# A change to a kernel

A Trainium2 kernel in raw Bass. Each change is traced through the code before it is run; then its result is given, and at the end why.

## The inputs

The reference program's inputs, by name, type and shape:

~~~text
x: float32 [32, 256, 128]
adj: float32 [32, 256, 256]
L0_gnn_epsilon: float32 []
L0_gnn_W1: float32 [128, 512]
L0_gnn_b1: float32 [512]
L0_gnn_rms_weight: float32 [512]
L0_gnn_W2: float32 [512, 128]
L0_gnn_b2: float32 [128]
L0_ffn_W_gat: float32 [128, 16]
L0_ffn_att_src: float32 [4, 4]
L0_ffn_att_dst: float32 [4, 4]
L0_ffn_b_gat: float32 [16]
L0_ffn_ln_gamma: float32 [16]
L0_ffn_ln_beta: float32 [16]
L0_ffn_W1: float32 [4, 128, 256]
L0_ffn_b1: float32 [4, 256]
L0_ffn_W2: float32 [4, 256, 128]
L0_ffn_b2: float32 [4, 128]
L0_ffn_edge_index: int32 [2, 524288]
~~~

## The kernel

This version passes the check below. Parts that the changes do not touch are left out, as marked.

~~~python
from contextlib import ExitStack
import concourse.bass as bass
from concourse import mybir
P = 128
GRAPHS, NODES, D = 32, 256, 128
H = 512
M = GRAPHS * NODES
TILES = M // P
EXPERTS, HEADS, F = 4, 4, 256
HK = HEADS * EXPERTS
EDGES = 524288
ECOLS = EDGES // P
ETILES = ECOLS + TILES
QUARTER = ECOLS // 4
ROW = 2 * HEADS + HK
OWN = M // P
# ... lines 17 to 21 left out
FULL_B, MID_B, KEEP_MID, KEEP_HIGH, OWNED = 3, 6, 64, 16, 384
MERGED = P * FULL_B + KEEP_MID + KEEP_HIGH + OWN
CHUNKS = OWNED // P
BATCH = 16
# ... lines 26 to 31 left out
LOW = -1e30
HC = H // P
FC = EXPERTS * F // P
GROUP, PAIR = 2 * P, 2
ARENA = 8 * OWNED * 2 + OWNED * ROW + 12 * OWNED
GROUPS = M // GROUP
KEPT = GROUPS // 4
EO = EXPERTS * D
PARTS = 4
PART_OWNERS, PART_TILES = P // PARTS, TILES // PARTS
BLOCK = 2
# ... lines 43 to 48 stand in the diff
          We1, be1, We2, be2, edges, out):
    fp32, i32, bf16 = mybir.dt.float32, mybir.dt.int32, mybir.dt.bfloat16
    ALU, ACT, AX = mybir.AluOpType, mybir.ActivationFunctionType, mybir.AxisListType
    ctx = ExitStack()
    with ctx:
        def sb(name, shape, dt=fp32):
            return ctx.enter_context(nc.sbuf_tensor("sb_" + name, shape, dt))
# ... lines 56 to 59 left out
        table = nc.dram_tensor("table", [M + 1, ROW], fp32, kind="Internal").ap()
        state = nc.dram_tensor("state", [M + 1, ROW], fp32, kind="Internal").ap()
        ident = sb("ident", [P, P])
        ones = sb("ones", [P, P])
        lower = sb("lower", [P, P])
        epsI = sb("epsI", [P, 4 * P])
        eps_c = sb("eps_c", [P, 1])
        w1 = sb("w1", [P, H])
# ... lines 68 to 74 stand in the diff
        bgat_r = sb("bgat_r", [P, HK])
        lng_r = sb("lng_r", [P, HK])
        lnb_r = sb("lnb_r", [P, HK])
# ... lines 78 to 86 stand in the diff
        lists = nc.dram_tensor("lists", [P * LIST, 1], i32, kind="Internal").ap()
        arena = sb("arena", [P, ARENA])
        def region(at):
# ... lines 90 to 136 left out
        marks = take([4, OWNED + 1])
        hot = [take([CHUNKS, OWN, BATCH], bf16) for _ in range(2)]
# ... lines 139 to 154 left out
        eo_back = [take([BLOCK_TILES, EO])] + [region(rows_at + k * CHUNKS * PART_OWNERS * ROW)([BLOCK_TILES, EO]) for k in range(PARTS - 1)]
# ... lines 156 to 182 left out
        chosen = epsI.rearrange("p (g c) -> p g c", g=PARTS)
# ... lines 184 to 207 left out
        agg = [late[:, k * part_words:(k + 1) * part_words].rearrange("p (t c) -> p t c", c=ROW) for k in range(2)]
        odd = [late[0:OWN, odd_at + k * part_words:odd_at + (k + 1) * part_words].rearrange("p (t c) -> p t c", c=ROW) for k in range(2)]
# ... lines 210 to 232 left out
        by_head = [iota_lo.rearrange("p a b -> p (a b)").bitcast(fp32)[:, k * OWNED:(k + 1) * OWNED] for k in range(2)]
        slow = [m[:, :].bitcast(fp32)[:, 0:TILES // 2 * ROW].rearrange("p (t c) -> p t c", c=ROW) for m in (far_lo, far_hi)]
# ... lines 235 to 237 left out
        sc = sb("sc", [P, TILES, EXPERTS])
        gates = sb("gates", [P, TILES, EXPERTS])
        ps_four = pb("four", [P, 4, 512])
        bank_T = ps_four[:, 0, :]
        bank_A = ps_four[:, 1, :]
        bank_O = ps_four[:, 2, :]
        bank_S = ps_four[:, 3, :]
        ps_H = pb("H", [P, 2, HC, NODES])
        ps_T = bank_T[:, :].rearrange("p (m n) -> p m n", m=2)
        ps_A, ps_Q = bank_A[:, 0:NODES], bank_A[:, NODES:NODES + 2]
        ps_O = bank_O[:, 0:2 * D].rearrange("p (u d) -> p u d", u=2)
        ps_B = bank_O[:, 2 * D:2 * D + 2 * ROW]
        ps_F = bank_O[:, 0:TILES]
        ps_R, ps_X = bank_S[:, 0:NODES], bank_S[:, NODES:2 * NODES]
# ... lines 252 to 258 stand in the diff
                 "idx_in_psum", "idx_done", "far_taken", "last_loaded", "terms_in_psum", "terms_ready",
                 "exp_in", "exp_done", "back_ready", "back_in_psum", "weights_back", "maxima_back", "vals_made",
                 "hots_built", "hi_ready", "rem_ready", "mid_ready", "lo_ready", "agg_in_psum", "agg_out",
                 "odd_moved", "diff_ready", "total_in_psum", "redo_ready",
                 "xn_ready", "adjT_in_psum", "adjT_ready", "aggT_in_psum", "aggT_ready", "h_in_psum",
                 "sq_ready", "ss_in_psum", "u_ready", "s_ready", "o_in_psum", "x1_ready", "x2n_ready",
# ... lines 265 to 274 stand in the diff
        tb_stored = [sem(f"tb_stored{p}") for p in range(2)]
        src_in, dst_in, state_in, row_stored = ([sem(f"{n}{p}") for p in range(2)]
# ... lines 277 to 280 left out
        eo_loaded = [sem(f"eo_loaded{k}") for k in range(PARTS)]
        rows_in = [sem(f"rows_in{g}") for g in range(PARTS)]
        odd_moved = [sem(f"odd_moved{g}") for g in range(PARTS)]
# ... lines 284 to 291 left out
        COUNTED_BEFORE, COUNT_STEPS = 58, 14
# ... lines 293 to 302 left out
        def some(eng, semaphore, value, most=GRAPHS):
            if not isinstance(value, int):
                eng.wait_ge(semaphore, value)
            elif value > 0:
                eng.wait_ge(semaphore, value if most is None else min(value, most))
# ... lines 308 to 310 left out
            return (i - p) // 2 if isinstance(i, int) else (i - p) >> 1
        def batch_rows(k):
# ... lines 313 to 318 stand in the diff
        others_bank = [bank_T[:, 0:D], bank_A[:, 0:D]] + [h[:, 0:D] for h in halfH]
        assert len(others) == len(others_bank)
        block = ctx.enter_context(nc.Block())
        @block.sync
        def _(sp):
            for c in range(4):
                for k, m in enumerate((src, dst)):
                    sp.dma_start(m[:, c * QUARTER:(c + 1) * QUARTER],
                                 edges[k, :].rearrange("(p c) -> p c", p=P)[:, c * QUARTER:(c + 1) * QUARTER]).then_inc(quarter_loaded[c], 16)
            n = 0
            for to, of in (
# ... lines 330 to 341 stand in the diff
                (bgat_r[:, :], b_gat[None, :].to_broadcast([P, HK])),
                (lng_r[:, :], ln_g[None, :].to_broadcast([P, HK])),
                (lnb_r[:, :], ln_b[None, :].to_broadcast([P, HK])),
            ):
                with nc.allow_non_contiguous_dma(reason="small constants"):
                    sp.dma_start(to, of).then_inc(s["weights"], 16)
                n += 1
            assert n == 16
            def step(i, p):
                q = 1 - p
                if on(i, -2):
                    some(sp, x_loaded[p], 16 * half(i + 2, p), None)
                    sp.dma_start(xs[:, bass.ds(2 * (i + 2), 2), :], x_t[bass.ds(i + 2, 1), :, :, :][0]).then_inc(x_loaded[p], 16)
                if on(i, -1):
                    some(sp, s["adjT_in_psum"], i)
# ... lines 357 to 365 left out
            sp.dma_start(last_node[:, :], table[M - 1:M, :].to_broadcast([P, ROW])).then_inc(s["last_loaded"], 16)
# ... lines 367 to 372 left out
            def load(b):
                k = SLOT_OF[b]
                if turns(b) > 1:
                    sp.wait_ge(s["combined"], max(n for n in range(b) if SLOT_OF[n] == k) + 1)
                if k:
                    sp.wait_ge(s["agg_in_psum"], 2 * k)
                sp.dma_start(eo_back[k][:, :, :].rearrange("p (g k) c -> p g (k c)", g=BLOCK), out_b[b, :, :, :]).then_inc(eo_loaded[k], 16)
# ... lines 380 to 397 left out
            def rstore(g, n, signal):
                sp.dma_start(out_t[bass.ds(g, n), :, :, :].rearrange("g q u d -> q g u d"),
                             xs[:, bass.ds(PAIR * g, PAIR * n), :].rearrange("q (g u) d -> q g u d", g=n)).then_inc(signal, 16)
            loaded = 1
            for b in range(BLOCKS):
# ... lines 403 to 406 left out
                sp.wait_ge(s["combined"], b + 1)
                rstore(BLOCK * b, BLOCK, out_stored[1])
            assert loaded == BLOCKS
            for g in range(KEPT_TILES // PAIR):
                sp.wait_ge(s["combined"], BLOCKS + g + 1)
                rstore(GROUPS - KEPT + g, 1, out_stored[1])
            for g in range(KEPT - KEPT_TILES // PAIR):
                sp.wait_ge(s["others_combined"], PAIR * (g + 1))
                rstore(GROUPS - KEPT + KEPT_TILES // PAIR + g, 1, out_stored[0])
            sp.wait_ge(out_stored[0], 16 * (KEPT - KEPT_TILES // PAIR))
            sp.wait_ge(out_stored[1], 16 * (BLOCKS + KEPT_TILES // PAIR))
# ... lines 418 to 421 left out
        def _(pool):
            pool.memset(ident[:, :], 0.0).then_inc(s["const_a"], 1)
            pool.memset(ones[:, :], 1.0).then_inc(s["const_a"], 1)
            pool.wait_ge(s["const_a"], 2)
            pool.affine_select(out=ident[:, :], in_=ident[:, :], compare_op=ALU.not_equal, fill=1.0,
                               base=0, pattern=[[-1, P]], channel_multiplier=1).then_inc(s["pool_const"], 1)
            pool.affine_select(out=lower[:, :], in_=ones[:, :], compare_op=ALU.is_gt, fill=0.0,
                               base=0, pattern=[[-1, P]], channel_multiplier=1).then_inc(s["pool_const"], 1)
            pool.memset(zrow[:, :], 0.0).then_inc(s["zero_done"], 1)
            pool.memset(st0[:, 0:HEADS], LOW).then_inc(s["zero_done"], 1)
            pool.memset(st0[:, HEADS:ROW], 0.0).then_inc(s["zero_done"], 1)
            pool.iota(iota_lo[:, :, :], pattern=[[1, P], [0, FB]], base=0, channel_multiplier=0, allow_small_or_imprecise_dtypes=True).then_inc(s["iotas"], 1)
            pool.iota(iota_own[:, :], pattern=[[1, OWN]], base=0, channel_multiplier=0, allow_small_or_imprecise_dtypes=True).then_inc(s["iotas"], 1)
            pool.iota(owner_mid[:, :], pattern=[[-2, P]], base=-2 * (K_REAL // OWN) - 1, channel_multiplier=0, allow_small_or_imprecise_dtypes=True).then_inc(s["iotas"], 1)
            pool.iota(owner_low[:, :], pattern=[[0, 1]], base=K_REAL << 13, channel_multiplier=OWN << 13).then_inc(s["iotas"], 1)
            pool.iota(list_base[:, :], pattern=[[2 * LIST, P]], base=FOUND, channel_multiplier=0, allow_small_or_imprecise_dtypes=True).then_inc(s["iotas"], 1)
            pool.iota(self_keys[:, :], pattern=[[1 << 13, OWN]], base=(K_REAL << 13) + M - 1, channel_multiplier=OWN << 13).then_inc(s["iotas"], 1)
# ... lines 439 to 461 left out
            with pool.If(again > 0):
                pool.wait_ge(s["sorted_over"], 1)
                pool.iota(srcs[:, ECOLS:ETILES], pattern=[[P, TILES]], base=0, channel_multiplier=1).then_inc(s["iota_done"], 1)
                pool.iota(dsts[:, ECOLS:ETILES], pattern=[[P, TILES]], base=0, channel_multiplier=1).then_inc(s["iota_done"], 1)
# ... lines 466 to 485 left out
        def _(pe):
            pe.wait_ge(s["pool_const"], 2)
            pe.wait_ge(s["weights"], 16 * 16)
            def step(i, p):
# ... lines 490 to 509 left out
                if on(i, 1):
                    pe.wait_ge(s["aggT_ready"], i)
                    some(pe, s["u_ready"], i - 2)
                    for c in range(HC):
                        last = nc.tensor.matmul(ps_H[:, q, c, :], w1[:, c * P:(c + 1) * P], aggT[:, q, :], start=True, stop=True)
                    last.then_inc(s["h_in_psum"], 1)
                if on(i, 0):
                    pe.wait_ge(s["xn_ready"], i + 1)
                    pe.wait_ge(s["adjT_ready"], i + 1)
                    some(pe, s["aggT_ready"], i)
                    some(pe, s["ms_ready"], i + 3, None)
                    for mt in range(2):
                        last = nc.tensor.matmul(ps_A, xn[:, p, mt, :], adjT[:, p, mt, :],
                                                start=(mt == 0), stop=(mt == 1))
                    last.then_inc(s["aggT_in_psum"], 1)
                if on(i, 3):
# ... lines 526 to 536 stand in the diff
                    some(pe, s["x2nT_ready"], i - 4)
                    some(pe, s["rb_ready"], i - 2)
                    for u in range(2):
                        last = nc.tensor.matmul(ps_R[:, u * P:(u + 1) * P], root[:, 2 + u:3 + u].to_broadcast([P, P]),
                                                ident[:, :], start=True, stop=True)
                    last.then_inc(s["rb_in_psum"], 1)
                if on(i, 4):
                    pe.wait_ge(s["x2n_ready"], i - 3)
                    some(pe, s["x2nT_ready"], i - 4)
                    for u in range(2):
                        last = nc.tensor.transpose(ps_X[:, u * P:(u + 1) * P], x2n[:, p, u, :], ident[:, :])
                    last.then_inc(s["x2nT_in_psum"], 1)
                if on(i, 1):
                    pe.wait_ge(s["sq_ready"], i)
                    some(pe, s["ms_ready"], i + 3, None)
                    some(pe, s["aggT_ready"], i + 1)
                    for u in range(2):
                        for c in range(HC):
# ... lines 555 to 557 left out
                if isinstance(i, int) and i == COUNT_STEPS:
# ... lines 559 to 561 left out
                    nc.tensor.matmul(windows_bank, above[:, :], ident[:, :], start=True, stop=False)
                    nc.tensor.matmul(windows_bank, ones[0:1, :], list_base[:, :], start=False, stop=True).then_inc(s["above_in_psum"], 1)
            pe.wait_ge(s["iotas"], 6)
            piped(pe, step, COUNT_STEPS + 2)
            obank = [bank_T[:, :], bank_A[:, :]]
            def experts(g, p, outs):
                more = not isinstance(g, int) or g < GROUPS
                for k in range(PAIR):
                    if more:
                        for e in (2 * k, 2 * k + 1):
                            some(pe, s["hh_ready"], 4 * g + e - 3, None)
                            for c in range(2):
                                last = nc.tensor.matmul(halfH[e][:, c * GROUP:(c + 1) * GROUP], we1[:, e, c * P:(c + 1) * P],
                                                        x2nT[:, bass.ds(g * GROUP, GROUP)], start=True, stop=True)
                            last.then_inc(s["hh_in_psum"], 1)
# ... lines 577 to 584 stand in the diff
                        last.then_inc(s["eo_in_psum"], 1)
            def chunk_idx(c):
# ... lines 587 to 589 left out
                for k in range(2):
                    last = nc.tensor.transpose(idx_bank[c % 2][:, k * P:(k + 1) * P], turned[:, k, c * P:(c + 1) * P], ident[:, :])
                last.then_inc(s["idx_in_psum"], 1)
            pe.wait_ge(s["be2_ready"], 1)
            experts(0, 0, False)
            experts(1, 1, True)
            for first, past, c in IDX_AFTER:
                with pe.Fori(first, past) as j:
# ... lines 598 to 618 left out
            nc.tensor.matmul(bank_S[:, 0:1], ones[:, :], count[:, 3:4], start=True, stop=True).then_inc(s["total_in_psum"], 1)
            pe.wait_ge(s["redo_ready"], 1)
            again = pe.value_load(redo[0:1, 0:1], min_val=0, max_val=1)
            with pe.If(again > 0):
                def edge_tile(t, p, j):
                    pe.wait_ge(s["dstf_ready"], t + 1)
                    pe.wait_ge(src_in[p], 16 * j + 16)
                    nc.tensor.matmul(bank_T[:, 0:P], dstf[:, 0:1].to_broadcast([P, P]), ident[:, :], start=True, stop=True)
                    for h in range(HEADS):
                        last = nc.tensor.matmul(halfH[0][:, h * P:(h + 1) * P], srow[:, h:h + 1].to_broadcast([P, P]),
                                                ident[:, :], start=True, stop=True)
                    last.then_inc(s["as_in_psum"], 1)
                    pe.wait_ge(s["vals_ready"], t + 1)
                    nc.tensor.matmul(bank_S[:, 0:ACC], eq[:, :], vals[:, :], start=True, stop=True).then_inc(s["sum_in_psum"], 1)
                with pe.Fori(0, ETILES // 2) as j:
                    edge_tile(2 * j, 0, j)
                    edge_tile(2 * j + 1, 1, j)
# ... lines 636 to 649 stand in the diff
                    pe.wait_ge(s["by_head_ready"], 2 * g + k + 1)
# ... lines 651 to 656 stand in the diff
                        last = nc.tensor.transpose(obank[k][:, c * P:(c + 1) * P], soft[:, k, c * P:(c + 1) * P], ident[:, :])
                    last.then_inc(s["back_in_psum"], 1)
                for k in (2 * g, 2 * g + 1):
# ... lines 660 to 673 stand in the diff
                for e in range(EXPERTS):
                    nc.tensor.matmul(others_bank[n], ident[:, :], of[:, e * D:(e + 1) * D], start=(e == 0), stop=False)
                nc.tensor.matmul(others_bank[n], ident[:, :], xs[:, t, :], start=False, stop=True).then_inc(s["others_in_psum"], 1)
        @block.scalar
        def _(act):
            for c in range(4):
# ... lines 680 to 682 left out
                nc.scalar.activation(counted, valid[:, c, :], ACT.Identity, accum_out=valid_n[:, c:c + 1]).then_inc(s["valid_counted"], 1)
            act.wait_ge(s["owners_ready"], 1)
            act.wait_ge(s["iotas"], 6)
            def count_above(first, past):
                for o in range(first, past):
                    if o:
                        act.wait_ge(s["above_counted"], o)
                    nc.scalar.activation(sign_out, owner, ACT.Sign, bias=owner_mid[:, o:o + 1], scale=2.0,
# ... lines 691 to 697 left out
            def step(i, p):
# ... lines 699 to 705 left out
                if on(i, 0):
                    act.wait_ge(s["aggT_in_psum"], i + 1)
                    some(act, s["h_in_psum"], i - 1)
                    nc.scalar.activation(aggT[:, p, :], ps_A, ACT.Identity).then_inc(s["aggT_ready"], 1)
                if on(i, 2):
# ... lines 711 to 713 left out
                    nc.scalar.activation(rb[:, :], ps_R, ACT.Identity).then_inc(s["rb_ready"], 1)
                if on(i, 4):
# ... lines 716 to 718 left out
                    nc.scalar.activation(x2nT[:, bass.ds((i - 4) * NODES, NODES)], ps_X,
                                         ACT.Identity).then_inc(s["x2nT_ready"], 1)
# ... lines 721 to 726 left out
                if isinstance(i, int) and 0 <= i < COUNT_STEPS:
                    each = (P - COUNTED_BEFORE) // COUNT_STEPS
                    count_above(COUNTED_BEFORE + i * each, COUNTED_BEFORE + (i + 1) * each)
                if isinstance(i, int) and i == COUNT_STEPS:
                    act.wait_ge(s["above_in_psum"], 1)
                    nc.scalar.activation(window_at[:, :], windows_bank, ACT.Identity, scale=0.5).then_inc(s["windows_ready"], 1)
            piped(act, step, COUNT_STEPS + 2)
            obank = [bank_T[:, :], bank_A[:, :]]
            def evacuate(g, k, to):
                act.wait_ge(s["eo_in_psum"], PAIR * g + k + 1)
                nc.scalar.activation(to(g, k), obank[k], ACT.Identity).then_inc(s["eo_used"], 1)
# ... lines 738 to 741 left out
            def experts(g, p, to):
                some(act, s["eo_in_psum"], 2 * g - 2, None)
                for e in range(EXPERTS):
                    act.wait_ge(s["hh_in_psum"], 4 * g + e + 1)
                    for c in range(2):
                        last = nc.scalar.activation(hh[p][:, 2 * e + c, :], halfH[e][:, c * GROUP:(c + 1) * GROUP], ACT.Gelu,
                                                    bias=be1_c[:, 2 * e + c:2 * e + c + 1])
# ... lines 749 to 770 left out
                    nc.scalar.activation(small[:, 4:6, :], small[:, 2:4, :], ACT.Exp).then_inc(s["ee_ready"], 1)
            for p in range(2):
                act.wait_ge(eo_stored[p], 16 * (GROUPS - KEPT) // 2)
# ... lines 774 to 783 stand in the diff
            def mid(k):
                act.wait_ge(s["rem_ready"], k + 1)
                nc.scalar.activation(parts[k % 2][:, :, :, 1, :], batch_rows(k), ACT.Identity).then_inc(s["mid_ready"], 1)
            def back(g, k, first, signal):
# ... lines 788 to 800 stand in the diff
                back(g, 0, HEADS, "weights_back")
                act.wait_ge(s["maxima_back"], g + 1)
                act.wait_ge(s["vals_made"], g + 1)
                hi(2 * g)
# ... lines 805 to 810 stand in the diff
                    mark(g + 1)
                act.wait_ge(s["merge_in"], g + 1)
                nc.scalar.activation(agg[g % 2][:, :, 0:HEADS], agg[g % 2][:, :, 0:HEADS], ACT.Exp)
# ... lines 814 to 819 stand in the diff
                for e in range(EXPERTS):
                    at = slice(e * D, (e + 1) * D)
                    last = nc.scalar.activation(of[:, at], of[:, at], ACT.Identity, scale=gates[:, t, e:e + 1])
                last.then_inc(s["gated"], 1)
            def keep_sum(n):
                act.wait_ge(s["others_in_psum"], n + 1)
                nc.scalar.activation(xs[:, others[n][1], :], others_bank[n], ACT.Identity).then_inc(s["others_combined"], 1)
# ... lines 827 to 834 left out
        def _(dve):
# ... lines 836 to 857 left out
            def top(sources, outs, passes):
                for n in range(passes):
                    marks = []
# ... lines 861 to 864 left out
                    for x_, o, mark in zip(sources, outs, marks):
                        dve.wait_ge(s["sorted_"], mark)
# ... lines 867 to 891 left out
            def link1(ins):
                setup[0] += 1
                ins.then_inc(s["setup_chain"], 1)
                dve.wait_ge(s["setup_chain"], setup[0])
            dve.wait_ge(s["weights"], 16 * 16)
            dve.wait_ge(s["pool_const"], 2)
            link1(V.memset(epsI[:, :], 0.0))
            for k in (0, 3):
                link1(V.tensor_scalar(epsI[:, k * P:(k + 1) * P], ident[:, :], eps_c[:, 0:1], None, ALU.mult))
            for k in range(2):
                link1(V.tensor_tensor(watt[:, k, :], wcat[:, 2 * HEADS:ROW], att_r[:, k, :], ALU.mult))
# ... lines 903 to 913 stand in the diff
            def mean_var(k, n, src, stats, mvs):
                for u in range(2):
# ... lines 916 to 922 left out
            def rsqrt(name, v, y, w, scratch, count, fillers=()):
                n, fillers = [0], list(fillers)
                def chain(ins):
                    n[0] += 1
                    ins.then_inc(s[name], 1)
                    if fillers:
                        fillers.pop(0)()
# ... lines 930 to 944 left out
            def step(i, p):
                q = 1 - p
                peeled = isinstance(i, int)
                if on(i, 0):
# ... lines 949 to 951 left out
                    V.tensor_tensor(adjT[:, p, :, :].rearrange("p a b -> p (a b)"), bank_T[:, :], epsI[:, :], ALU.add).then_inc(s["adjT_ready"], 1)
                if on(i, -1):
                    if peeled:
                        dve.wait_ge(s["ln1_mv"], i + 2)
# ... lines 956 to 970 left out
                if on(i, -2):
# ... lines 972 to 975 left out
                    def aggregate():
                        alone(dve)
                        dve.wait_ge(s["ln1_stats"], i + 3)
                        V.bn_aggr(mv[:, p, 0, :], st[:, 0, :])
                    fillers += [load_stats,
                                lambda: V.bn_stats(st[:, 1, :], tiles(i + 2)[1]).then_inc(s["ln1_stats"], 1)]
                if on(i, -2):
                    fillers += [aggregate, lambda: V.bn_aggr(mv[:, p, 1, :], st[:, 1, :]).then_inc(s["ln1_mv"], 1)]
# ... lines 984 to 1005 left out
                if on(i, 3):
                    xg = xs[:, bass.ds(2 * (i - 3), 2), :]
                    dve.wait_ge(s["o_in_psum"], i - 2)
                    V.tensor_tensor(xg, xg, ps_O, ALU.add).then_inc(s["x1_ready"], 1)
# ... lines 1010 to 1042 left out
            for c in range(CHUNKS):
# ... lines 1044 to 1053 left out
                V.tensor_tensor(index[:, at], index[:, at].bitcast(i32), tmp[:, at], ALU.add).then_inc(s["own_ready"], 1)
# ... lines 1055 to 1060 left out
            V.reduce_sum(count[:, 0:1], empty, AX.X).then_inc(s["marks_made"], 1)
# ... lines 1062 to 1073 left out
            def hot_block(b, k):
# ... lines 1075 to 1077 left out
                V.tensor_tensor(hot_hi[k], far_hi[:, bass.ds(b * FB, FB)].unsqueeze(1).to_broadcast([P, OWN, FB]),
                                iota_lo[:, 0:OWN, :], ALU.is_equal).then_inc(s["hot_built"], 1)
# ... lines 1080 to 1092 left out
            V.tensor_scalar(count[:, 3:4], count[:, 3:4], float(OWN - OWNED), None, ALU.add).then_inc(s["diff_ready"], 1)
# ... lines 1094 to 1097 left out
            V.tensor_scalar(redo[:, :], bank_S[:, 0:1], 0.5, None, ALU.is_gt).then_inc(s["redo_ready"], 1)
# ... lines 1099 to 1108 left out
            with dve.If(again > 0):
# ... lines 1110 to 1117 left out
                dve.wait_ge(s["iota_done"], 2)
                LINKS = 11
                def edge_tile(t, p, j):
                    k = [0]
                    def chain(ins):
                        k[0] += 1
                        ins.then_inc(s["edge_chain"], 1)
                        dve.wait_ge(s["edge_chain"], LINKS * t + k[0])
# ... lines 1126 to 1131 left out
                    V.tensor_scalar(eq[:, :], bank_T[:, 0:P], dstf[:, 0:1], None, ALU.is_equal).then_inc(s["eq_ready"], 1)
# ... lines 1133 to 1144 left out
                    V.tensor_tensor(small[:, 3, :], strow[:, 0:HEADS], newrow[:, 0:HEADS], ALU.subtract).then_inc(s["mnew_ready"], 1)
# ... lines 1146 to 1151 left out
                    V.tensor_tensor(vals[:, HEADS:ACC].rearrange("p (h k) -> p h k", h=HEADS),
                                    srow[:, 2 * HEADS:ROW].rearrange("p (h k) -> p h k", h=HEADS),
                                    small[:, 4, :].unsqueeze(2).to_broadcast([P, HEADS, EXPERTS]), ALU.mult).then_inc(s["vals_ready"], 1)
# ... lines 1155 to 1184 left out
            def weights(g):
                dve.wait_ge(s["marks_ready"], g + 1)
# ... lines 1187 to 1195 left out
                V.tensor_tensor(a_s, a_s, w0, ALU.add)
                slink(V.tensor_tensor(w1_, w1_, w0, ALU.add))
                V.scalar_tensor_tensor(a_s, a_s, 0.2, a_s, ALU.mult, ALU.max)
                slink(V.scalar_tensor_tensor(w1_, w1_, 0.2, w1_, ALU.mult, ALU.max))
                V.tensor_tensor(a_s, a_s, w1_, ALU.subtract).then_inc(s["exp_in"], 1)
                V.tensor_tensor(a_d, w1_, self_x, ALU.mult).then_inc(s["back_ready"], 1)
            def values(g):
                dve.wait_ge(s["weights_back"], g + 1)
                for h in range(HEADS):
                    at = slice(2 * HEADS + h * EXPERTS, 2 * HEADS + (h + 1) * EXPERTS)
                    last = V.tensor_tensor(rows[:, g, :, :, at], rows[:, g, :, :, at],
                                           rows[:, g, :, :, HEADS + h].unsqueeze(3).to_broadcast([P, CHUNKS, PART_OWNERS, EXPERTS]), ALU.mult)
                last.then_inc(s["vals_made"], 1)
            def remainder(k):
                dve.wait_ge(s["hi_ready"], k + 1)
                V.tensor_tensor(batch_rows(k), batch_rows(k), parts[k % 2][:, :, :, 0, :], ALU.subtract).then_inc(s["rem_ready"], 1)
            def lowest(k):
                dve.wait_ge(s["mid_ready"], k + 1)
# ... lines 1214 to 1224 stand in the diff
                new_m, fe, NH = part_tiles(a_dst, g), part_tiles(far_e, g), [P, PART_TILES, HEADS]
                dve.wait_ge(odd_moved[g], 16)
                dve.wait_ge(s["agg_out"], 2 * g + 2)
                slink(V.tensor_tensor(new_m, old_m, fe, ALU.max))
                V.tensor_tensor(old_m, old_m, new_m, ALU.subtract)
                V.tensor_tensor(fe, fe, new_m, ALU.subtract).then_inc(s["merge_in"], 1)
                dve.wait_ge(s["merge_exp"], g + 1)
                V.tensor_tensor(den_n, den_n, old_m, ALU.mult)
                slink(V.tensor_tensor(fe, fe, part_tiles(far, g).unsqueeze(2).to_broadcast(NH), ALU.mult))
                for h in range(HEADS):
                    at = slice(h * EXPERTS, (h + 1) * EXPERTS)
                    V.tensor_tensor(acc_n[:, :, at], acc_n[:, :, at], old_m[:, :, h].unsqueeze(2).to_broadcast([P, PART_TILES, EXPERTS]), ALU.mult)
                    last = V.tensor_tensor(gf[:, :, at], fe[:, :, h].unsqueeze(2).to_broadcast([P, PART_TILES, EXPERTS]),
                                           far_h[:, at].unsqueeze(1).to_broadcast([P, PART_TILES, EXPERTS]), ALU.mult)
                slink(last)
                slink(V.tensor_tensor(den_n, den_n, fe, ALU.add))
                slink(V.tensor_tensor(acc_n, acc_n, gf[:, :, :], ALU.add))
                whole = agg[g % 2]
                slow_g = slow[g // 2][:, g % 2 * PART_TILES:(g % 2 + 1) * PART_TILES, :]
                slink(V.scalar_tensor_tensor(whole, whole, keep[:, 0:1], slow_g, ALU.mult, ALU.add))
            gates_n = [0]
            def glink(ins):
                gates_n[0] += 1
                ins.then_inc(s["gate_chain"], 1)
                dve.wait_ge(s["gate_chain"], gates_n[0])
# ... lines 1250 to 1254 left out
            def gating(g):
# ... lines 1256 to 1274 left out
                glink(V.tensor_tensor(gf[:, :, :], gf[:, :, :], over(lnb_r[:, :], T16, 1), ALU.add))
                glink(V.reduce_sum(sc_g, gf[:, :, :].rearrange("p t (h k) -> p t k h", h=HEADS), AX.X))
                glink(V.tensor_scalar(sc_g, sc_g, 1.0 / HEADS, None, ALU.mult))
                beaten = gw[:, :, 0:12].rearrange("p t (e f) -> p t e f", e=EXPERTS)
                for f in range(EXPERTS):
                    for e in range(f + 1, EXPERTS):
# ... lines 1281 to 1283 left out
                cnt = gf[:, :, 0:EXPERTS]
                glink(V.reduce_sum(cnt, beaten, AX.X))
                glink(V.tensor_scalar(cnt, cnt, 1.5, None, ALU.is_lt))
                glink(V.reduce_max(mean, sc_g, AX.X))
                V.tensor_tensor(sc_g, sc_g, over(mean, [P, PART_TILES, EXPERTS], 2), ALU.subtract).then_inc(s["gates_e"], 1)
                dve.wait_ge(s["gates_exp"], g + 1)
                glink(V.tensor_tensor(gates_g, gates_g, cnt, ALU.mult))
                glink(V.reduce_sum(mean, gates_g, AX.X))
                glink(V.reciprocal(mean, mean))
# ... lines 1293 to 1334 stand in the diff
                        if e:
                            dve.wait_ge(s["comb_chain"], base + (e - 1) * n + u + 1)
                        last = V.scalar_tensor_tensor(row, eo_kept[:, first + u, e * D:(e + 1) * D],
                                                      gates[:, TILES - PAIR * KEPT + first + u, e:e + 1], row, ALU.mult, ALU.add)
                        if e < EXPERTS - 1:
                            last.then_inc(s["comb_chain"], 1)
                        elif u % PAIR:
                            last.then_inc(s["combined"], 1)
# ... lines 1343 to 1365 left out
~~~

## The check

Each version is built for the chip and then run in the instruction-level simulator with its race detector on. The run must end, and the outputs must be finite and agree with the reference within bounds. A version can fail by a data race, a semaphore race, a deadlock, NaN or inf, wrong values, a read of memory that it has not written, or a refusal by the build. The simulator fills memory that was never written with NaN and refuses most reads of bytes that still belong to an earlier tile.

## Change 1, to the kernel above

~~~diff
--- before.py
+++ after.py
@@ -43,6 +43,7 @@
 BLOCK_TILES = BLOCK * PAIR
 BLOCKS = (GROUPS - KEPT) // BLOCK
 PART_BLOCKS = BLOCKS // (PARTS - 1)
+PER_BANK = 6
 SLOT_OF = (0, 1, 0, 1, 0, 1, 2, 0, 1, 2, 3, 0)
 KEPT_TILES = 10
 def build(nc, x, adj, eps, W1, b1, rms_w, W2, b2, W_gat, att_src, att_dst, b_gat, ln_g, ln_b,
@@ -68,7 +69,8 @@
         b1_c = sb("b1_c", [P, HC])
         rms_c = sb("rms_c", [P, HC])
         w2 = sb("w2", [P, HC, D])
-        b2_r = sb("b2_r", [1, D])
+        b2_r = sb("b2_r", [3, D])
+        b2_parts = sb("b2_parts", [3, 3, D], bf16)
         wcat = sb("wcat", [P, ROW])
         watt = sb("watt", [P, 2, HK])
         att_r = sb("att_r", [P, 2, HK])
@@ -78,9 +80,9 @@
         we1 = sb("we1", [P, EXPERTS, F])
         be1_c = sb("be1_c", [P, FC])
         we2 = sb("we2", [P, FC, D])
-        be2_r = sb("be2_r", [1, EO])
-        be2_parts = sb("be2_parts", [1, 3, EO], bf16)
-        ones_row = sb("ones_row", [1, P], bf16)
+        be2_r = sb("be2_r", [3, EO])
+        be2_parts = sb("be2_parts", [3, 3, EO], bf16)
+        ones_rows = sb("ones_rows", [3, P], bf16)
         xs = sb("xs", [P, TILES, D])
         x2nT = sb("x2nT", [P, M])
         outputs = nc.dram_tensor("outputs", [(GROUPS - KEPT) * P, PAIR * EO], fp32, kind="Internal").ap()
@@ -252,7 +254,9 @@
         windows_bank = bank_O[:, 2 * D + 2 * ROW:2 * D + 2 * ROW + P]
         idx_bank = [bank_S[:, 0:2 * P], bank_S[:, 2 * P:4 * P]]
         halfH = [ps_H[:, k, 2 * j:2 * j + 2, :].rearrange("p a b -> p (a b)") for k in range(2) for j in range(2)]
-        sums = [ps_H[:, :, :, :].rearrange("p a b n -> p (a b n)").rearrange("p (g w) -> p g w", g=4), ps_four[:, :, :]]
+        sums = [ps_H[:, :, :, :].rearrange("p a b n -> p (a b n)").rearrange("p (g w) -> p g w", g=4)[:, 0:3, :], ps_four[:, 0:3, :]]
+        marks_bank = [halfH[2], bank_O[:, :]]
+        block_bank = [bank_S[:, :], halfH[3]]
         banks = [bank_T[:, :], bank_A[:, :]] + halfH + [bank_O[:, :], bank_S[:, :]]
         names = ["valid_ready", "valid_counted", "prep", "sorted_", "sent_ready", "owners_ready", "above_counted", "above_in_psum", "windows_ready", "list_pad", "iotas", "hot_built",
                  "hot_used", "far_added", "merge_in", "merge_exp", "lists_stored", "windows_in", "own_prep", "marks_made", "marks_in_psum", "marks_ready", "by_head_ready", "rows_cleared", "slow_zero", "own_ready",
@@ -265,10 +269,10 @@
                  "x2nT_in_psum", "x2nT_ready", "tb_in_psum", "tb_ready", "weights", "const_a", "wcat_ready",
                  "state_init", "pool_const", "edges_loaded", "edges_ready", "sorted_over", "idx_ready", "dstf_ready",
                  "eq_ready", "as_in_psum", "mnew_ready", "ee_ready", "vals_ready", "sum_in_psum", "newrow_ready",
-                 "setup_chain", "be2_ready", "idx_out", "edge_chain", "gate_chain", "comb_chain", "ln1_stats", "ln1_mv", "ln2_stats",
+                 "setup_chain", "be2_ready", "b2_ready", "idx_out", "edge_chain", "gate_chain", "comb_chain", "ln1_stats", "ln1_mv", "ln2_stats",
                  "ln2_mv", "ms_ready", "newton", "root_ready", "rb_in_psum", "rb_ready", "gate_newton", "agg_in",
                  "gates_e", "gates_exp", "gates_ready", "hh_in_psum", "hh_ready", "eo_in_psum", "eo_used",
-                 "combined", "others_combined", "others_in_psum", "gated", "iota_done", "zero_done"]
+                 "scaled", "block_in_psum", "combined", "others_combined", "others_in_psum", "gated", "iota_done", "zero_done"]
         s = {n: sem(n) for n in names}
         x_loaded = [sem(f"x_loaded{p}") for p in range(2)]
         adj_loaded = [sem(f"adj_loaded{p}") for p in range(2)]
@@ -313,6 +317,11 @@
             return rows[:, k // 2, :, k % 2 * BATCH:(k % 2 + 1) * BATCH, :]
         def turns(b):
             return sum(SLOT_OF[n] == SLOT_OF[b] for n in range(b + 1))
+        def blocks_in(g):
+            if not g:
+                return [], []
+            of = [PART_BLOCKS * (g - 1) + b for b in range(PART_BLOCKS)]
+            return (of[:1], of[1:]) if g < PARTS - 1 else (of[:2], of[2:])
         def part_tiles(m, g):
             return m[:, g * PART_TILES:(g + 1) * PART_TILES]
         others = [(eo_kept[:, t, :], TILES - PAIR * KEPT + t) for t in range(KEPT_TILES, PAIR * KEPT)]
@@ -330,12 +339,12 @@
                 (w1[:, :], W1), (b1_c[:, :], b1.rearrange("(c p) -> p c", p=P)),
                 (rms_c[:, :], rms_w.rearrange("(c p) -> p c", p=P)),
                 (w2[:, :, :], W2.rearrange("(c p) d -> p c d", p=P)),
-                (b2_r[:, :], b2[None, :]),
+                (b2_r[:, :], b2[None, :].to_broadcast([3, D])),
                 (eps_c[:, :], eps[None, :].to_broadcast([P, 1])),
                 (we1[:, :, :], We1.rearrange("e d f -> d e f")),
                 (be1_c[:, :], be1.rearrange("e (c p) -> p (e c)", p=P)),
                 (we2[:, :, :], We2.rearrange("e (c p) d -> p (e c) d", p=P)),
-                (be2_r[:, :], be2.rearrange("e d -> (e d)")[None, :]),
+                (be2_r[:, :], be2.rearrange("e d -> (e d)")[None, :].to_broadcast([3, EO])),
                 (wcat[:, 2 * HEADS:ROW], W_gat),
                 (att_r[:, 0, :], att_src.rearrange("h k -> (h k)")[None, :].to_broadcast([P, HK])),
                 (att_r[:, 1, :], att_dst.rearrange("h k -> (h k)")[None, :].to_broadcast([P, HK])),
@@ -526,11 +535,12 @@
                     pe.wait_ge(s["s_ready"], i - 2)
                     some(pe, s["x1_ready"], i - 3)
                     some(pe, s["tb_ready"], i - 4)
+                    pe.wait_ge(s["b2_ready"], 1)
+                    nc.tensor.matmul(ps_O, ones_rows[:, :], b2_parts[:, 2, :].unsqueeze(1).to_broadcast([3, 2, D]), start=True, stop=False)
                     for nt in range(2):
-                        nc.tensor.matmul(ps_O[:, nt, :], ones[0:1, :], b2_r[:, :], start=True, stop=False)
                         for c in range(HC):
                             last = nc.tensor.matmul(ps_O[:, nt, :], ss[:, q, c, nt * P:(nt + 1) * P], w2[:, c, :],
-                                                    start=False, stop=(c == HC - 1))
+                                                    start=False, stop=(nt == 1 and c == HC - 1))
                     last.then_inc(s["o_in_psum"], 1)
                 if on(i, 2):
                     pe.wait_ge(s["root_ready"], i + 2)
@@ -577,8 +587,7 @@
                     if outs:
                         pe.wait_ge(s["hh_ready"], 4 * g)
                         some(pe, s["eo_used"], 2 * (g - 1) + k - 1, None)
-                        for part in range(3):
-                            nc.tensor.matmul(obank[k], ones_row[:, :], be2_parts[:, part, :], start=(part == 0), stop=False)
+                        nc.tensor.matmul(obank[k], ones_rows[:, :], be2_parts[:, 2, :], start=True, stop=False)
                         for j in range(FC):
                             last = nc.tensor.matmul(obank[k][:, (j // 2) * D:(j // 2 + 1) * D], hh[1 - p][:, j, k * P:(k + 1) * P],
                                                     we2[:, j, :], start=False, stop=(j == FC - 1))
@@ -636,14 +645,23 @@
                 pe.wait_ge(s["rows_cleared"], 1)
             def mark(g):
                 if g:
-                    pe.wait_ge(s["agg_out"], 2 * g - 1)
+                    pe.wait_ge(s["agg_out"], 2 * g)
                     pe.wait_ge(s["marks_ready"], g)
                 for k, m in enumerate((self_, empty)):
-                    last = nc.tensor.matmul(halfH[2 + k][:, 0:OWNED], chosen[:, g, :], m, start=True, stop=True)
+                    last = nc.tensor.matmul(marks_bank[k][:, 0:OWNED], chosen[:, g, :], m, start=True, stop=True)
                 last.then_inc(s["marks_in_psum"], 1)
+            def block_sum(b):
+                pe.wait_ge(s["scaled"], b + 1)
+                some(pe, s["combined"], b - 1, None)
+                of = eo_back[SLOT_OF[b]]
+                for e in range(EXPERTS):
+                    last = nc.tensor.matmul(block_bank[b % 2], ident[:, :], of[:, :, e * D:(e + 1) * D],
+                                            start=(e == 0), stop=(e == EXPERTS - 1))
+                last.then_inc(s["block_in_psum"], 1)
             pe.wait_ge(s["marks_made"], 1)
             mark(0)
             for g in range(PARTS):
+                early, late_ = blocks_in(g)
                 if g:
                     pe.wait_ge(s["agg_out"], 2 * g)
                 for k in range(2):
@@ -651,6 +669,8 @@
                     for c in range(CHUNKS):
                         last = nc.tensor.transpose(halfH[k][:, c * P:(c + 1) * P], by_head[k][:, c * P:(c + 1) * P], ident[:, :])
                     last.then_inc(s["terms_in_psum"], 1)
+                for b in early:
+                    block_sum(b)
                 for k, ready in ((1, "back_ready"), (0, "exp_done")):
                     pe.wait_ge(s[ready], g + 1)
                     for c in range(CHUNKS):
@@ -660,14 +680,16 @@
                     pe.wait_ge(s["hots_built"], k + 1)
                     pe.wait_ge(s["lo_ready"], k + 1)
                     for b in range(BATCH):
-                        at = b % 4 * 3 * ROW
+                        at = b % PER_BANK * 3 * ROW
                         for c in range(CHUNKS):
-                            last = nc.tensor.matmul(sums[k % 2][0:OWN, b // 4, at:at + 3 * ROW], hot[k % 2][:, c, :, b],
+                            last = nc.tensor.matmul(sums[k % 2][0:OWN, b // PER_BANK, at:at + 3 * ROW], hot[k % 2][:, c, :, b],
                                                     parts[k % 2][:, c, b, :, :].rearrange("p s v -> p (s v)"),
                                                     start=(c == 0), stop=(c == CHUNKS - 1))
                     last.then_inc(s["agg_in_psum"], 1)
                 if g + 1 < PARTS:
                     mark(g + 1)
+                for b in late_:
+                    block_sum(b)
             pe.wait_ge(s["agg_out"], 2 * PARTS)
             for n, (of, t) in enumerate(others):
                 pe.wait_ge(s["gated"], n + 1)
@@ -774,10 +796,10 @@
             def mark(g):
                 act.wait_ge(s["marks_in_psum"], g + 1)
                 some(act, s["back_ready"], g, None)
-                nc.scalar.activation(marks[:, 0, 0:OWNED], halfH[2][:, 0:OWNED], ACT.Identity)
-                nc.scalar.activation(marks[:, 1, 0:OWNED], halfH[2][:, 0:OWNED], ACT.Identity, bias=ones[:, 0:1], scale=-1.0)
-                nc.scalar.activation(marks[:, 2, 0:OWNED], halfH[2][:, 0:OWNED], ACT.Identity, scale=LOW)
-                nc.scalar.activation(marks[:, 3, 0:OWNED], halfH[3][:, 0:OWNED], ACT.Identity, scale=LOW).then_inc(s["marks_ready"], 1)
+                nc.scalar.activation(marks[:, 0, 0:OWNED], marks_bank[0][:, 0:OWNED], ACT.Identity)
+                nc.scalar.activation(marks[:, 1, 0:OWNED], marks_bank[0][:, 0:OWNED], ACT.Identity, bias=ones[:, 0:1], scale=-1.0)
+                nc.scalar.activation(marks[:, 2, 0:OWNED], marks_bank[0][:, 0:OWNED], ACT.Identity, scale=LOW)
+                nc.scalar.activation(marks[:, 3, 0:OWNED], marks_bank[1][:, 0:OWNED], ACT.Identity, scale=LOW).then_inc(s["marks_ready"], 1)
             def hi(k):
                 some(act, s["agg_in_psum"], k - 1, None)
                 nc.scalar.activation(parts[k % 2][:, :, :, 0, :], batch_rows(k), ACT.Identity).then_inc(s["hi_ready"], 1)
@@ -788,13 +810,31 @@
                 act.wait_ge(s["back_in_psum"], 2 * g + (1 if k else 2))
                 nc.scalar.activation(rows[:, g, :, :, first:first + HEADS].rearrange("p c o h -> p c h o"),
                                      obank[k][:, 0:OWNED].rearrange("p (c h o) -> p c h o", c=CHUNKS, h=HEADS), ACT.Identity).then_inc(s[signal], 1)
-            mark(0)
-            for g in range(PARTS):
+            def scale_block(b):
+                act.wait_ge(s["gates_ready"], b // PART_BLOCKS + 1)
+                act.wait_ge(eo_loaded[SLOT_OF[b]], 16 * turns(b))
+                for u in range(BLOCK_TILES):
+                    for e in range(EXPERTS):
+                        of = eo_back[SLOT_OF[b]][:, u, e * D:(e + 1) * D]
+                        last = nc.scalar.activation(of, of, ACT.Identity, scale=gates[:, b * BLOCK_TILES + u, e:e + 1])
+                last.then_inc(s["scaled"], 1)
+            def by_heads(g):
                 act.wait_ge(rows_in[g], 16 * CHUNKS * PART_OWNERS)
                 for k in range(2):
                     some(act, s["terms_in_psum"], 2 * (g - 1) + k + 1, None)
                     nc.scalar.activation(by_head[k].rearrange("p (c h o) -> p c h o", c=CHUNKS, h=HEADS),
                                          rows[:, g, :, :, k * HEADS:(k + 1) * HEADS].rearrange("p c o h -> p c h o"), ACT.Identity).then_inc(s["by_head_ready"], 1)
+            mark(0)
+            for g in range(PARTS):
+                early, late_ = blocks_in(g)
+                if g < PARTS - 1:
+                    by_heads(g)
+                    for b in early:
+                        scale_block(b)
+                else:
+                    for b in early:
+                        scale_block(b)
+                    by_heads(g)
                 act.wait_ge(s["exp_in"], g + 1)
                 nc.scalar.activation(soft[:, 0, :], soft[:, 0, :], ACT.Exp).then_inc(s["exp_done"], 1)
                 back(g, 1, 0, "maxima_back")
@@ -805,6 +845,8 @@
                 hi(2 * g + 1)
                 mid(2 * g)
                 mid(2 * g + 1)
+                for b in late_[:2]:
+                    scale_block(b)
                 act.wait_ge(s["agg_out"], 2 * g + 2)
                 act.dma_start(agg[g % 2][OWN:P, :, :], odd[g % 2][:, :, :]).then_inc(odd_moved[g], 16)
                 if g + 1 < PARTS:
@@ -814,6 +856,8 @@
                 nc.scalar.activation(part_tiles(far_e, g), part_tiles(far_e, g), ACT.Exp).then_inc(s["merge_exp"], 1)
                 act.wait_ge(s["gates_e"], g + 1)
                 nc.scalar.activation(part_tiles(gates, g), part_tiles(sc, g), ACT.Exp).then_inc(s["gates_exp"], 1)
+                for b in late_[2:]:
+                    scale_block(b)
             act.wait_ge(s["gates_ready"], PARTS)
             def gate(n):
                 of, t = others[n]
@@ -903,11 +947,16 @@
                 V.reduce_sum(wcat[:, k * HEADS:(k + 1) * HEADS],
                              watt[:, k, :].rearrange("p (h k) -> p h k", h=HEADS), AX.X).then_inc(s["wcat_ready"], 1)
             link1(V.memset(var[:, :], 1.0))
-            V.memset(ones_row[:, :], 1.0)
-            for k in range(2):
-                link1(V.tensor_copy(be2_parts[:, k, :], be2_r[:, :]))
-                link1(V.tensor_tensor(be2_r[:, :], be2_r[:, :], be2_parts[:, k, :], ALU.subtract))
-            V.tensor_copy(be2_parts[:, 2, :], be2_r[:, :]).then_inc(s["be2_ready"], 1)
+            V.memset(ones_rows[:, :], 1.0)
+            def stack(of, to):
+                for k in range(2):
+                    link1(V.tensor_copy(to[:, k, :], of[:, :]))
+                    link1(V.tensor_tensor(of[:, :], of[:, :], to[:, k, :], ALU.subtract))
+                link1(V.tensor_scalar(to[:, 2, :], to[:, 0, :], ident[0:3, 0:1], None, ALU.mult))
+                link1(V.scalar_tensor_tensor(to[:, 2, :], to[:, 1, :], ident[0:3, 1:2], to[:, 2, :], ALU.mult, ALU.add))
+                return V.scalar_tensor_tensor(to[:, 2, :], of[:, :], ident[0:3, 2:3], to[:, 2, :], ALU.mult, ALU.add)
+            stack(b2_r, b2_parts).then_inc(s["b2_ready"], 1)
+            stack(be2_r, be2_parts).then_inc(s["be2_ready"], 1)
             def link(name, value, ins):
                 ins.then_inc(s[name], 1)
                 dve.wait_ge(s[name], value)
@@ -1214,11 +1263,12 @@
                 V.tensor_tensor(parts[k % 2][:, :, :, 2, :], batch_rows(k), parts[k % 2][:, :, :, 1, :], ALU.subtract).then_inc(s["lo_ready"], 1)
             def take_bank(k):
                 dve.wait_ge(s["agg_in_psum"], k + 1)
-                by_part = sums[k % 2][0:OWN, :, 0:4 * 3 * ROW].rearrange("p g (t u s v) -> p g t u s v", u=2, s=3, v=ROW)
-                tiles_ = slice(BATCH // 2 * (k % 2), BATCH // 2 * (k % 2 + 1))
-                outs = [m[k // 2 % 2][0:OWN, tiles_, :].rearrange("p (g t) v -> p g t v", g=4) for m in (agg, odd)]
-                for u, o in enumerate(outs):
-                    last = V.reduce_sum(o, by_part[:, :, :, u, :, :].rearrange("p g t s v -> p g t v s"), AX.X)
+                for first, past, each in ((0, 2, PER_BANK), (2, 3, BATCH - 2 * PER_BANK)):
+                    by_bank = sums[k % 2][0:OWN, first:past, 0:each * 3 * ROW].rearrange("p g (t u s v) -> p g t u s v", u=2, s=3, v=ROW)
+                    at = BATCH // 2 * (k % 2) + first * PER_BANK // 2
+                    for u, m in enumerate((agg, odd)):
+                        o = m[k // 2 % 2][0:OWN, at:at + (past - first) * each // 2, :].rearrange("p (g t) v -> p g t v", g=past - first)
+                        last = V.reduce_sum(o, by_bank[:, :, :, u, :, :].rearrange("p g t s v -> p g t v s"), AX.X)
                 last.then_inc(s["agg_out"], 1)
             def merge(g):
                 old_m, den_n, acc_n = agg[g % 2][:, :, 0:HEADS], agg[g % 2][:, :, HEADS:2 * HEADS], agg[g % 2][:, :, 2 * HEADS:ROW]
@@ -1293,42 +1343,35 @@
                 V.tensor_tensor(gates_g, gates_g, over(mean, [P, PART_TILES, EXPERTS], 2), ALU.mult).then_inc(s["gates_ready"], 1)
                 dve.wait_ge(s["gates_ready"], g + 1)
             def combine(b):
-                first = b * BLOCK_TILES
-                of = eo_back[SLOT_OF[b]]
-                dve.wait_ge(eo_loaded[SLOT_OF[b]], 16 * turns(b))
-                for e in range(EXPERTS):
-                    for u in range(BLOCK_TILES):
-                        row = xs[:, first + u, :]
-                        if e:
-                            dve.wait_ge(s["comb_chain"], (b * (EXPERTS - 1) + e - 1) * BLOCK_TILES + u + 1)
-                        last = V.scalar_tensor_tensor(row, of[:, u, e * D:(e + 1) * D], gates[:, first + u, e:e + 1],
-                                                      row, ALU.mult, ALU.add)
-                        if e < EXPERTS - 1:
-                            last.then_inc(s["comb_chain"], 1)
-                last.then_inc(s["combined"], 1)
+                dve.wait_ge(s["block_in_psum"], b + 1)
+                to = xs[:, b * BLOCK_TILES:(b + 1) * BLOCK_TILES, :]
+                V.tensor_tensor(to, to, block_bank[b % 2].rearrange("p (t d) -> p t d", t=BLOCK_TILES), ALU.add).then_inc(s["combined"], 1)
             for g in range(PARTS):
-                before = [PART_BLOCKS * (g - 1) + b for b in range(PART_BLOCKS)] if g else []
+                early, late_ = blocks_in(g)
                 hots_of(2 * g)
                 hots_of(2 * g + 1)
                 if g == PARTS - 1:
-                    combine(before.pop(0))
-                    combine(before.pop(0))
+                    for b in early:
+                        combine(b)
                 weights(g)
                 values(g)
                 remainder(2 * g)
                 remainder(2 * g + 1)
                 lowest(2 * g)
                 lowest(2 * g + 1)
-                for b in before[:len(before) // 2]:
-                    combine(b)
+                if g < PARTS - 1:
+                    for b in early:
+                        combine(b)
                 take_bank(2 * g)
                 take_bank(2 * g + 1)
-                for b in before[len(before) // 2:]:
+                merge(g)
+                for b in late_[:1]:
                     combine(b)
-                merge(g)
                 gating(g)
+                for b in late_[1:]:
+                    combine(b)
             def combine_kept(first, n):
-                base = BLOCKS * (EXPERTS - 1) * BLOCK_TILES + (EXPERTS - 1) * first
+                base = (EXPERTS - 1) * first
                 for e in range(EXPERTS):
                     for u in range(n):
                         row = xs[:, TILES - PAIR * KEPT + first + u, :]
~~~

### Trace

1. Hunks in order.
 - `PER_BANK = 6` is added.
 - `b2_r`, `be2_r` grow to 3 rows; `b2_parts`, `be2_parts`, `ones_rows` are bf16 with 3 rows.
 - `sums` shrinks to three banks a set; `marks_bank`, `block_bank` are new views of PSUM.
 - Semaphores `b2_ready`, `scaled`, `block_in_psum` are added; `blocks_in` splits the blocks into early and late.
 - Two bias loads become broadcasts.
 - The bias matmuls of `ps_O` and `obank` become one matmul each.
 - PE: `mark` waits for `agg_out` 2g, `block_sum` is added, aggregation uses six owners a bank.
 - ACT: `mark` reads `marks_bank`; `scale_block` and `by_heads` are added.
 - DVE: `stack`, the `take_bank` split, and `combine` from PSUM, reordered around `merge` and `gating`.

2. Bias writers. Do all three rows hold data before use? The DMAs broadcast to `[3, D]` and `[3, EO]`, the DMA count stays 16, and DVE waits `weights` 256. In `stack`, part 0 is the bf16 head, part 1 the head of the remainder, and `of` the rest. Columns 0, 1, 2 of `ident[0:3]` select row 0, 1, 2, so `to[:, 2, :]` holds one part per row. Each read-after-write in it goes through `link1`. A matmul with `ones_rows` of K=3 sums the parts. PE waits `b2_ready` and `be2_ready`. The bytes are there.

3. `ps_O` is 2 x 128 columns in one bank. One start matmul covers 256 columns; the eight later matmuls add with `start=False`. The PSUM page of the Trainium skill says a start clears bits over the whole bank; the old form started twice there, the new form once. The new form keeps both halves set.

4. Aggregation arithmetic. ROW = 24, so an owner takes 72 columns and six take 432 of 512. b = 0..5, 6..11, 12..15 go to banks 0, 1, 2. `take_bank` reads (0, 2, 6): 2 x 3 tiles at `8*(k%2)`, six tiles; then (2, 3, 4): two tiles at offset 6. Eight tiles are filled, and `agg_out` rises on the last reduction. This agrees with `PART_TILES` = 16 over two batches.

5. Bank map. `sums[0]` = halfH 0, 1, 2; `sums[1]` = T, A, O; marks = halfH[2] and O; blocks = S (even b) and halfH[3] (odd b). Do marks meet an unread sum? `mark(g)` waits `agg_out` 2g, so both banks of the previous part are taken. Do sums overwrite unread marks? Batch 0 needs `lo_ready`, which descends from `weights(g)` after `marks_ready` g+1. For `mark(0)`, earlier use of bank_O (`ps_F`) ends in lines not printed, so that point is not decided here.

6. Blocks. BLOCKS = 12, PART_BLOCKS = 4: g=1 has [0], [1,2,3]; g=2 has [4], [5,6,7]; g=3 has [8,9], [10,11]. Consecutive blocks alternate banks, and `some(pe, s["combined"], b - 1, None)` makes block 2 wait for combined 1 (block 0) and block 11 for combined 10 (block 9). A block bank is thus not rewritten by the next block before its reader.

7. Is there a cycle? At g=1, ACT scales 0 after `gates_ready` 1; PE sums it before the back transposes; DVE combines it before `take_bank(2)`. ACT then scales 1 and 2; block 2 reloads slot 0 after combined 1, which DVE reaches without those scales. Block 3 reloads slot 1 after combined 2; DVE does `combine(1)` after `merge(1)`, and ACT scales 3 only after the merge's and gates' exponentials. At g=2, block 6 uses slot 2, free after `agg_in_psum` 4. At g=3, ACT scales 8 and 9 before `by_heads(3)`; they need gates 3 and combined up to 7, all from part 2. Block 10 needs `agg_in_psum` 6, block 11 combined 8. The loads' placement in SP (lines 403 to 406) is left out; printed waits form no cycle.

8. In-place scaling. ACT writes `eo_back` after the load, PE reads after `scaled`, DVE raises `combined` after `block_in_psum`, and the next load of the slot waits for the old block's `combined`. The old DVE wait on `eo_loaded` has moved to ACT. Ordered.

9. New users of halfH[3] against the tail. `others_bank` is T, A, then halfH 0..3, so n = 5 is `halfH[3]`; `others` has tiles 10..15, six entries, so n = 5 does run. Its PE waits are `pe.wait_ge(s["agg_out"], 2 * PARTS)` and `pe.wait_ge(s["gated"], n + 1)`. Block 11 is odd, so its sum also lies in halfH[3], read by `combine(11)`. Does something order that read before matmul n = 5?

10. DVE at g=3 runs take_bank(6), take_bank(7), `merge(3)`, `combine(10)`, `gating(3)`, then `combine(11)`. `agg_out` 8 comes before `combine(11)`. `gated` comes from ACT, which passed `act.wait_ge(s["gates_ready"], PARTS)`; that increment is in `gating(3)`, also before `combine(11)`. PE's last wait on `combined` is the one for block 11, value 10, which covers blocks 0..9. Every wait PE makes before n = 5 can therefore pass with `combine(11)` still pending. `keep_sum` waits only `others_in_psum`, and the printed part of `gate` has no `combined` wait. ACT's calling loop (lines 827 to 833) is left out; before the change these blocks never touched PSUM, so that loop needed no such wait.

11. Would timing hide it? ACT must scale six tiles, four activations each, before `gated` 6, so the DVE read probably finishes first and values may come out right. The detector looks for an ordering, however. The PSUM page of the Trainium skill says two engines on one bank and quadrant need a semaphore between them. The pair is a DVE read and a PE overwrite of the same 128 columns, partitions 0 to 127.

12. The other tail banks: T, A and halfH 0..2 were last read by `take_bank(6)` and `take_bank(7)`, closed by `agg_out` 8. bank_S, with block 10, is not among `others_bank`. The flaw is confined to halfH[3].

13. Weighing. Bias stacking, bank packing, marks and slot reuse close. The remaining fault is on every schedule: the read of block 11's sum in halfH[3] and the matmul of the sixth kept tile into that bank have no printed chain between them, so a race report is the expected first failure. A hidden wait in ACT's final loop is what could overturn this.

Verdict before the run: it fails with a data race (chance of passing: 17 in 100).

### Result

The version failed with a data race.

~~~text
PsumBankConflict: PSUM bank conflict (core 0): PE WRITE(ps_H) and the earlier DVE READ(ps_H) both use PSUM bank 7, partitions 0-31, and nothing orders them: the earlier instruction is DVE instruction #2537 and engine PE is only synchronized with DVE instructions through #2536.
Prior Instruction I-8207 : DVE TensorTensor wait:S[block_in_psum]>=12 out=[dt.float32@sb_xs_set+5632:[[8192, 128], [1, 512]]] in=[dt.float32@sb_xs_set+5632:[[8192, 128], [1, 512]], dt.float32@ps_H_set+1536:[[2048, 128], [1, 512]]] op=AluOpType.add  update:S[combined]++1
Current Instruction I-3405 :  PE Matmult wait:S[gated]>=6 out=[dt.float32@ps_H_set+1536:[[2048, 128], [1, 128]]] in=[dt.float32@sb_x2nT_set+7680:[[8192, 128], [1, 128]], dt.float32@sb_ident_set:[[128, 128], [1, 128]]] start_tensor_calc=True stop_tensor_calc=False tile_size=(128, 128) tile_position=(0, 0) 
~~~

## Trying a fix

Steps 9 and 10 found this fault: I-8207, waiting for `block_in_psum` 12, is `combine(11)`; I-3405, waiting for `gated` 6, is kept matmul n = 5 in `halfH[3]`. PE must wait for `combined` 12; one wait before the tail loop supplies it.

~~~diff
--- before.py
+++ after.py
@@ -692,4 +692,5 @@
                     block_sum(b)
             pe.wait_ge(s["agg_out"], 2 * PARTS)
+            pe.wait_ge(s["combined"], BLOCKS)
             for n, (of, t) in enumerate(others):
                 pe.wait_ge(s["gated"], n + 1)
~~~

`combined` reaches 12 only at `combine(11)`, so the read of `halfH[3]` ends before any kept matmul. PE has by then issued `block_sum(11)`, so no cycle arises. Later `combined` increments come from DVE after the counted ones, as with SP's existing wait for 12. What remains open is a second fault in the final combines or wrong values, which the early stop could hide. Chance of passing: 88 in 100.

The patched version passed the check.

The run confirms that PE's wait for `combined` 12 orders the pair and brings no deadlock; the patched version was not run on a chip. The patch cures the fault but adds more order than needed: kept matmuls n = 0 to 4 use other banks, yet now wait for `combine(11)` too. "PE must wait for `combined` 12" is too strong: by the printed lines n = 5 could use `bank_O` instead, whose last read `agg_out` 8 closes.

## Why change 1 failed

In the passing base, `halfH[3]` held aggregation sums and marks. Its last DVE read was in `take_bank`, and `agg_out` 8 closed it, so the tail needed no `combined` wait.

The PSUM page of the Trainium skill says the hardware does not arbitrate two engines on one bank and quadrant. A chip would lack the order too: an overlap can raise an error and spoil data, and an early matmul overwrites part of the sum before it is read (not run).

The trace in hindsight. The forecast was right; steps 9 and 10 decided it, and both hold. Step 11 names only the 128 columns that both touch; in the message the read covers 512. Steps 5, 7 and 10 leaned on left-out lines (the end of `ps_F`, SP's load placement, ACT's last loop). The first result settles the doubt in step 10, since no hidden wait ordered the pair; the pass of the patched version settles the other two for the simulator. It showed no second fault.

To carry over. When a change gives a PSUM bank a new reader, find every later writer of that bank under all its aliases, and check that the writer's waits, directly or through other engines, order it after the new read and not just after the old one.
